# A change to a kernel

A Trainium2 kernel in raw Bass. Each change is traced through the code before it is run; then its result is given, and at the end why.

## The inputs

The reference program's inputs, by name, type and shape:

~~~text
x: float32 [32, 256, 256]
ctx_1024: float32 [32, 77, 256]
mask_BxS2_ik0: int32 [32, 77]
L0_xattn_w_attn: float32 [256, 768]
L0_xattn_b_attn: float32 [768]
L0_xattn_w_oproj: float32 [256, 256]
L0_xattn_b_oproj: float32 [256]
L0_xattn_w_fc: float32 [256, 1024]
L0_xattn_b_fc: float32 [1024]
L0_xattn_w_mproj: float32 [1024, 256]
L0_xattn_b_mproj: float32 [256]
L0_xattn_ln1_g: float32 [256]
L0_xattn_ln1_b: float32 [256]
L0_xattn_ln2_g: float32 [256]
L0_xattn_ln2_b: float32 [256]
L1_xattn_W1: float32 [256, 256]
L1_xattn_b1: float32 [256]
L1_xattn_W2: float32 [256, 256]
L1_xattn_b2: float32 [256]
~~~

## The kernel

This version passes the check below. Parts that the changes do not touch are left out, as marked.

~~~python
from contextlib import ExitStack
import numpy as np
import concourse.bass as bass
from concourse import mybir
ALU = mybir.AluOpType
ACT = mybir.ActivationFunctionType
F32 = mybir.dt.float32
BF16 = mybir.dt.bfloat16
F16 = mybir.dt.float16
I32 = mybir.dt.int32
AX_X = mybir.AxisListType.X
P = 128
B, S, D = 32, 256, 256
SE = 77
H, HD = 16, 16
F = 4 * D
KC = D // P
TB = S // P
FC = F // P
QH = 4
# ... lines 21 to 26 left out
ROW_MASK = SLOTS * HD
ROW_SELF = ROW_MASK + 2
ROW_CROSS = ROW_SELF + 2
ROWS = ROW_CROSS + 2
COL_Q, COL_K, COL_C = 0, S, 2 * S
COLS = 2 * S + SE
GROUPS = 2
GH = H // GROUPS
SELF0, SELF1, CROSS = 0, QH * S, QH * S + QH * P
QUAD_COLS = CROSS + QH * S
V_PARTS = 3
HV = V_PARTS * HD + 1
HALF_UNITS = QH * 2
UNITS = TB * HALF_UNITS
# ... lines 41 to 47 stand in the diff
        self.n, self.half, self.par = n, half, par
def wait(eng, sem, value):
    if not (isinstance(value, int) and value <= 0):
        eng.wait_ge(sem, value)
def build(nc, x, xT, ctx_t, ctxT, mask, w_qk, b_qk, w_v, b_v, w_o, b_o, w_fc, b_fc, w_m, b_m,
          g1, be1, g2, be2, w1T, b1, w2T, b2, out):
    ctx = ExitStack()
    with ctx:
        def sb(name, shape, dt=F32):
            return ctx.enter_context(nc.sbuf_tensor(name, shape, dt))
        def bank(name):
            return ctx.enter_context(nc.psum_tensor(name, [P, 512], F32))
        def sem(name):
            return ctx.enter_context(nc.semaphore(name))
        parts_dram = nc.dram_tensor("parts_scratch", (3, P, GROUPS, COLS), BF16, kind="Internal").ap()
        mask_dram = nc.dram_tensor("mask_scratch", (B, 2, SE), BF16, kind="Internal").ap()
# ... lines 64 to 73 left out
        bv2, bo2, bm2, b22 = (sb(n, [P, TB, D]) for n in ("bv2", "bo2", "bm2", "b22"))
# ... lines 75 to 85 left out
        xTs = [sb(f"xTs{p}", [P, KC, S]) for p in range(2)]
        cTs = [sb(f"cTs{p}", [P, KC, SE]) for p in range(2)]
# ... lines 88 to 90 left out
        stack = [sb(f"stack{p}", [ROWS, H, COLS], BF16) for p in range(2)]
# ... lines 92 to 94 left out
        v_f = sb("v_f", [P, 3, D])
# ... lines 96 to 99 left out
        mT = sb("mT", [4 * H, S], BF16)
        pf = [sb(f"pf{p}", [P, QUAD_COLS]) for p in range(2)]
        ph = [sb(f"ph{p}", [P, QUAD_COLS], F16) for p in range(2)]
        pl = [sb(f"pl{p}", [P, QUAD_COLS], F16) for p in range(2)]
        osum = sb("osum", [P, UNITS, HD])
        rden = sb("rden", [P, UNITS])
        onorm = sb("onorm", [P, UNITS, HD])
        att = sb("att", [P, TB, H, HD])
# ... lines 108 to 117 left out
        nb = sb("nb", [P, TB, D])
        hid = sb("hid", [P, FC, S])
        z = y
        h1 = sb("h1", [P, TB, D])
# ... lines 122 to 124 left out
        p2 = sb("p2", [P, TB, SE])
        den2 = sb("den2", [P, TB])
        rden2 = sb("rden2", [P, TB])
        p2T = sb("p2T", [SE, S])
        x2 = sb("x2", [P, TB, D])
        x2T = sb("x2T", [P, KC, S])
        x2b = n1
# ... lines 132 to 138 stand in the diff
        const_pool = sem("const_pool")
        const_dve = sem("const_dve")
        const_dma = sem("const_dma")
        mask_in = sem("mask_in")
# ... lines 143 to 145 left out
        max_in = [sem("max_in0"), sem("max_in1")]
# ... lines 147 to 149 left out
        qk_evac = sem("qk_evac")
        qk_hi, qk_rest, qk_mid, qk_low = (sem(n) for n in ("qk_hi", "qk_rest", "qk_mid", "qk_low"))
        v_ready = sem("v_ready")
        v_evac = sem("v_evac")
        v_hi, v_rest, v_mid, v_low = (sem(n) for n in ("v_hi", "v_rest", "v_mid", "v_low"))
        s_ready = sem("s_ready")
        s_done = sem("s_done")
# ... lines 157 to 159 left out
        mt_evac = sem("mt_evac")
        t_ready = sem("t_ready")
        t_done = sem("t_done")
        causal_done = sem("causal_done")
        ph_self = sem("ph_self")
        ph_cross = sem("ph_cross")
        pl_self = sem("pl_self")
        pl_cross = sem("pl_cross")
        pv_ready = sem("pv_ready")
        rden_ready = sem("rden_ready")
        pv_evac = sem("pv_evac")
        onorm_ready = sem("onorm_ready")
        att_ready = sem("att_ready")
        gc0_ready = sem("gc0_ready")
# ... lines 174 to 197 left out
        def run(eng, body):
            def python_body(i):
                body(i, lambda n: Seq(n, n // 2, n % 2) if 0 <= n < B else None)
            for i in range(-2, 2):
                python_body(i)
            with eng.Fori(0, (B - 4) // 2) as j:
                for u in range(2):
# ... lines 205 to 212 stand in the diff
        def _(sp):
            def load_x(s):
                sp.dma_start(xTs[s.par][:, :, :], xT[s.n]).then_inc(x_in[s.par], 16)
                sp.dma_start(cTs[s.par][:, :, :], ctxT[s.n]).then_inc(x_in[s.par], 16)
            sp.dma_start(mask_i[:, :], mask[:, :]).then_inc(mask_in, 16)
            sp.dma_start(xTs[0][:, :, :], xT[0]).then_inc(x_in[0], 16)
            sp.dma_start(cTs[0][:, :, :], ctxT[0]).then_inc(x_in[0], 16)
            loads = [(wqk[:, :, :, :, :], w_qk), (bqk[:, :, :], b_qk), (wv[:, :, :], w_v)]
            loads += [(t[:, b, :], v.partition_broadcast(P)) for t, v in ((bv2, b_v), (bo2, b_o), (bm2, b_m), (b22, b2))
# ... lines 222 to 225 left out
            for dst, src in loads:
                sp.dma_start(dst, src).then_inc(w_in, 16)
# ... lines 228 to 241 left out
            def stack_reads(s):
# ... lines 243 to 248 left out
                src = parts_dram.rearrange("a (d h) g c -> (a d) (h g) c", d=HD)
                done = 0
                for rows, parts in ((0, 3), (3, 2), (5, 1)):
                    sp.dma_start(st[rows * HD:(rows + parts) * HD, :, COL_Q:COL_Q + S],
                                 src[0:parts * HD, :, COL_Q:COL_Q + S]).then_inc(stack_in[s.par], 16)
                    done += 1
                for slot, part in enumerate(K_PARTS):
                    sp.dma_start(st[slot * HD:(slot + 1) * HD, :, COL_K:COLS],
                                 src[part * HD:(part + 1) * HD, :, COL_K:COLS]).then_inc(stack_in[s.par], 16)
                    done += 1
                assert done == MAIN_READS
            def body(i, at):
                c, a, b, q = seqs(i, at)
                if q and (i is None or q.n >= 2):
                    sp.wait_ge(v_ready, 2 * (q.n - 1))
                    load_x(q)
                if a:
                    wait(sp, gc1_ready, 5 * (a.n - 1))
                    wait(sp, xb_ready, a.n - 1)
# ... lines 268 to 273 stand in the diff
                    sp.wait_ge(qk_low, b.n + 1)
# ... lines 275 to 285 stand in the diff
                    sp.wait_ge(o_ready, c.n + 1)
                    sp.dma_start(out[c.n], o_sb[:, :, :]).then_inc(out_done[c.par], 16)
            run(sp, body)
            for p in range(2):
                sp.wait_ge(out_done[p], 16 * (B // 2))
        @block.tensor
        def _(pe):
# ... lines 293 to 295 left out
            pe.wait_ge(const_dma, 16 * N_CONST_DMA)
            def numerators(s, q, banks):
                st = stack[s.par]
                if q == 0 and 0 in banks:
# ... lines 300 to 308 stand in the diff
                    for e, h4 in enumerate(heads):
                        h = QH * q + h4
                        first, last = e == 0, e == len(heads) - 1
                        if n < 2:
                            mm = nc.tensor.matmul(t[:, e * S:(e + 1) * S], st[0:ROWS, h, COL_K:COL_K + P],
                                                  st[0:ROWS, h, COL_Q:COL_Q + S], start=first, stop=last,
                                                  skip_group_check=True)
                        elif n == 2:
                            mm = nc.tensor.matmul(t[:, e * P:(e + 1) * P], st[0:ROWS, h, COL_K + P:COL_K + S],
                                                  st[0:ROWS, h, COL_Q + P:COL_Q + S], start=first, stop=last,
                                                  skip_group_check=True)
                        else:
                            mm = nc.tensor.matmul(t[0:SE, e * S:(e + 1) * S], st[0:ROWS, h, COL_C:COLS],
                                                  st[0:ROWS, h, COL_Q:COL_Q + S], start=first, stop=last,
                                                  skip_group_check=True)
                    mm.then_inc(t_ready, 1)
            def products(s, q, qb):
                qn = 4 * s.n + q
                if qb == 0:
                    pe.wait_ge(pl_self, qn + 1)
                    pe.wait_ge(pl_cross, qn + 1)
                if q == 0 and qb == 0:
                    pe.wait_ge(v_hi, s.n + 1)
                    pe.wait_ge(v_mid, s.n + 1)
# ... lines 333 to 339 stand in the diff
                        u = 2 * h4 + e
                        if e == 0:
                            blocks = [(0, P, SELF0 + h4 * S + qb * P)]
                            if qb == 1:
                                blocks.append((1, P, SELF1 + h4 * P))
                        else:
# ... lines 346 to 352 stand in the diff
                mm.then_inc(pv_ready, 1)
            def row_scores(s, banks):
                st = stack[s.par]
                R = ROW_SELF
# ... lines 357 to 365 stand in the diff
                        o = t[:, :].rearrange("p (a c) -> p a c", a=2)
                        nc.tensor.matmul(o[:, :, P:S], identb[:, :], causal[:, 0:2, :], start=True, stop=False,
                                         skip_group_check=True)
                        for a in range(2):
                            h = 2 * m + a
                            mm = nc.tensor.matmul(o[:, a, :], st[0:R, h, COL_Q + P:COL_Q + S],
                                                  st[0:R, h, COL_K:COL_K + S], start=False, stop=a == 1,
                                                  skip_group_check=True)
                    elif m < 12:
# ... lines 375 to 377 left out
                        for a in range(4):
                            h = 4 * (m - 8) + a
                            mm = nc.tensor.matmul(o[:, a, :], st[0:R, h, COL_Q:COL_Q + P],
                                                  st[0:R, h, COL_K:COL_K + P], start=False, stop=a == 3,
                                                  skip_group_check=True)
                    else:
                        qb, run_ = divmod(m - 12, 3)
                        heads = range(CROSS_RUN * run_, min(CROSS_RUN * run_ + CROSS_RUN, H))
                        for a, h in enumerate(heads):
                            mm = nc.tensor.matmul(t[:, a * SE:(a + 1) * SE], st[0:R, h, COL_Q + qb * P:COL_Q + (qb + 1) * P],
                                                  st[0:R, h, COL_C:COLS], start=a == 0, stop=a == len(heads) - 1,
                                                  skip_group_check=True)
                    mm.then_inc(s_ready, 1)
            def max_transposes(s):
# ... lines 392 to 405 stand in the diff
                for k in range(KC):
                    if t < 2:
                        mm = nc.tensor.matmul(ga[:, t * D:(t + 1) * D], xTs[s.par][:, k, t * P:(t + 1) * P], wv[:, k, :],
                                              start=t == 0 and k == 0, stop=k == KC - 1, skip_group_check=True)
                    else:
                        mm = nc.tensor.matmul(ga[0:SE, 0:D], cTs[s.par][:, k, :], wv[:, k, :], start=k == 0,
                                              stop=k == KC - 1)
                if t > 0:
                    mm.then_inc(v_ready, 1)
            def queries(s, step, g):
                if g == 0:
                    if step == 0:
                        pe.wait_ge(x_in[s.par], 32 * (s.half + 1))
                        wait(pe, qk_evac, 6 * s.n)
# ... lines 420 to 428 stand in the diff
                if g == GROUPS - 1:
                    mm.then_inc(qk_ready, 1)
            def into_gc1(s, use):
                wait(pe, gc1_evac, 5 * s.n + use)
            def transposes(src, dst):
                for k in range(KC):
                    for t in range(TB):
                        mm = nc.tensor.transpose(dst[:, k * S + t * P:k * S + (t + 1) * P],
                                                 src[:, t, k * P:(k + 1) * P], ident[:, :])
                return mm
            def by_token(dst, lhs, rhs, t):
                for k in range(KC):
                    mm = nc.tensor.matmul(dst[:, t * D:(t + 1) * D], lhs[:, k, t * P:(t + 1) * P], rhs[:, k, :],
                                          start=t == 0 and k == 0, stop=k == KC - 1, skip_group_check=True)
                return mm
            def up(s, j, e):
                dst = (gc[0], ga)[j % 2]
# ... lines 446 to 453 left out
                for k in range(KC):
                    mm = nc.tensor.matmul(dst[:, e * S:(e + 1) * S], wfc[:, k, f * P:(f + 1) * P], nT[:, k, :],
# ... lines 456 to 458 left out
            def down(s, j, e):
# ... lines 460 to 464 left out
                for t in range(TB):
                    mm = nc.tensor.matmul(gc[1][:, t * D:(t + 1) * D], hid[:, f, t * P:(t + 1) * P], wm[:, f, :],
# ... lines 467 to 469 left out
            def scores2(s, t):
# ... lines 471 to 473 left out
                for k in range(KC):
                    mm = nc.tensor.matmul(gc[0][:, t * SE:(t + 1) * SE], hT[:, k, t * P:(t + 1) * P], cTt[s.par][:, k, :],
# ... lines 476 to 478 left out
            def relu_in(s, f):
                if f == 0:
                    pe.wait_ge(gc1_evac, 5 * s.n + 4)
                for k in range(KC):
                    mm = nc.tensor.matmul(gc[0][:, f * S:(f + 1) * S], w1s[:, k, f * P:(f + 1) * P], x2T[:, k, :],
# ... lines 484 to 502 left out
            def numerator2_transposes(s):
                pe.wait_ge(p2_ready, 2 * s.n + 2)
                into_gc1(s, 2)
                for t in range(TB):
                    mm = nc.tensor.transpose(gc[1][0:SE, t * P:(t + 1) * P], p2[:, t, :], ident[:, :])
                mm.then_inc(gc1_ready, 1)
            def products2(s):
                pe.wait_ge(gc1_evac, 5 * s.n + 3)
                for t in range(TB):
                    mm = nc.tensor.matmul(gc[0][:, t * D:(t + 1) * D], p2T[:, t * P:(t + 1) * P], ct[s.par][:, :],
# ... lines 513 to 518 left out
            def relu_out(s, t):
# ... lines 520 to 522 left out
                mm = by_token(gc[1], r2T, w2s, t)
                if t == TB - 1:
                    mm.then_inc(gc1_ready, 1)
            def body(i, at):
                c, a, b, q = seqs(i, at)
                def do(s, step, *args):
                    if s:
                        step(s, *args)
                do(a, row_scores, (0, 1, 2))
# ... lines 532 to 556 stand in the diff
                do(c, up, 3, 1)
                do(c, down, 2, 0)
                do(c, down, 2, 1)
                do(a, numerators, 0, (0,))
                do(c, down, 3, 0)
                do(a, numerators, 0, (1, 2))
                do(c, down, 3, 1)
                do(a, numerators, 0, (3, 4))
# ... lines 565 to 575 stand in the diff
                do(a, numerators, 2, (0,))
                do(c, scores2, 0)
# ... lines 578 to 590 stand in the diff
                do(c, products2)
                do(a, numerators, 3, (2, 3))
# ... lines 593 to 604 stand in the diff
        @block.scalar
        def _(act):
            act.wait_ge(w_in, 16 * N_LOADS)
            def exps(s, q, banks):
                qn = 4 * s.n + q
                if 0 in banks:
                    wait(act, pl_self, qn - 1)
                    wait(act, pl_cross, qn - 1)
                dst = pf[q % 2]
                places = ((P, SELF0), (P, SELF0 + 512), (P, SELF1), (SE, CROSS), (SE, CROSS + 512))
                for n in banks:
# ... lines 616 to 623 stand in the diff
                nc.scalar.activation(ph[q % 2][0:SE, CROSS:QUAD_COLS], pf[q % 2][0:SE, CROSS:QUAD_COLS],
                                     ACT.Copy).then_inc(ph_cross, 1)
            def queries_out(s, step):
# ... lines 627 to 633 stand in the diff
                                         bias=bqk[:, which, g:g + 1]).then_inc(qk_evac, 1)
            def gelu(s, j):
                act.wait_ge(up_ready, 4 * s.n + j + 1)
                if j == 0:
                    wait(act, gc1_ready, 5 * (s.n - 1) + 2)
                for e in range(2):
                    f = 2 * j + e
                    nc.scalar.activation(hid[:, f, :], (gc[0], ga)[j % 2][:, e * S:(e + 1) * S], ACT.Gelu_apprx_tanh,
                                         bias=bfc[:, f:f + 1]).then_inc(gelu_done, 1)
            def from_gc0(s, use, dst, src):
                act.wait_ge(gc0_ready, 6 * s.n + use)
                nc.scalar.activation(dst, src, ACT.Copy).then_inc(gc0_evac, 1)
            def from_gc1(s, use, dst, src):
                act.wait_ge(gc1_ready, 5 * s.n + use)
                nc.scalar.activation(dst, src, ACT.Copy).then_inc(gc1_evac, 1)
            def flat(t):
                return t[:, :, :].rearrange("p k s -> p (k s)")
            def body(i, at):
                c, a, b, q = seqs(i, at)
# ... lines 653 to 669 stand in the diff
                    exps(a, 1, (0,))
# ... lines 671 to 689 stand in the diff
                    wait(act, rden2_ready, c.n)
# ... lines 691 to 702 stand in the diff
                    from_gc1(c, 4, flat(x2T), gc[1][:, :])
                if a:
                    exps(a, 3, (4,))
                    high_cross(a, 3)
                if c:
                    act.wait_ge(gc0_ready, 6 * c.n + 6)
# ... lines 709 to 713 left out
        def _(dve):
# ... lines 715 to 720 left out
            v.tensor_scalar(mask_p[:, 0, :], mask_f[:, :], -99840.0 * HD ** 0.5, None, ALU.mult)
            v.tensor_scalar(mask_p[:, 1, :], mask_f[:, :], (NEG + 99840.0) * HD ** 0.5, None, ALU.mult).then_inc(const_dve, 1)
            v.memset(half_pow[:, :], -0.5).then_inc(const_dve, 1)
            v.memset(vp[:, :, :, V_PARTS * HD:HV], 1.0).then_inc(const_dve, 1)
            v.memset(v_f[:, 2, :], 0.0).then_inc(const_dve, 1)
            dve.wait_ge(w_in, 16 * N_LOADS)
            v.tensor_scalar(wo[:, :, :], wo[:, :, :], 0.5, None, ALU.mult).then_inc(const_dve, 1)
            dve.wait_ge(const_dve, N_CONST_DVE)
            dve.wait_ge(const_pool, N_CONST_POOL)
            def heads(t, blk=slice(0, 3)):
                return t[:, blk, :].rearrange("p b (h d) -> p (b h) d", d=HD)
            def part(k):
# ... lines 733 to 748 stand in the diff
                v.reciprocal(rden[:, units], o[:, :, V_PARTS * HD]).then_inc(rden_ready, 1)
                v.tensor_reduce(osum[:, units, :], o[:, :, 0:V_PARTS * HD].rearrange("p u (k d) -> p u d k", d=HD),
                                AX_X, ALU.add).then_inc(pv_evac, 1)
            def norm(s, q):
                qn = 4 * s.n + q
                dve.wait_ge(rden_ready, 2 * qn + 2)
                dve.wait_ge(pv_evac, 2 * qn + 2)
                wait(dve, att_ready, qn)
                r = rden[:, :]
                rb = bass.AP(r.tensor, r.offset, [[UNITS, P], [1, UNITS], [0, HD]])
                v.tensor_tensor(onorm[:, :, :], osum[:, :, :], rb, ALU.mult).then_inc(onorm_ready, 1)
                dve.wait_ge(onorm_ready, qn + 1)
                if q == 0:
                    wait(dve, gc0_ready, 6 * (s.n - 1) + 1)
                on = onorm[:, :, :].rearrange("p (t h a) d -> p a t h d", t=TB, a=2)
                for t in range(TB):
                    ins = v.tensor_tensor(att[:, t, QH * q:QH * q + QH, :], on[:, 0, t], on[:, 1, t], ALU.add)
                ins.then_inc(att_ready, 1)
            def row_max(s, banks):
                for m in banks:
# ... lines 769 to 775 stand in the diff
                        src, dst = t[:, :].rearrange("p (a c) -> p a c", a=4), mx[:, 0, 0, 4 * (m - 8):4 * (m - 7)]
                    else:
                        qb, run_ = divmod(m - 12, 3)
                        h0, h1_ = CROSS_RUN * run_, min(CROSS_RUN * run_ + CROSS_RUN, H)
                        src = t[:, 0:(h1_ - h0) * SE].rearrange("p (a c) -> p a c", c=SE)
                        dst = mx[:, qb, 1, h0:h1_]
                    v.tensor_reduce(dst, src, AX_X, ALU.max, negate=True).then_inc(s_done, 1)
            def max_parts(s):
                dve.wait_ge(s_done, S_BANKS * (s.n + 1))
                wait(dve, mt_ready, s.n)
                for t in range(TB):
                    ins = v.tensor_copy(mparts[:, t, :, 0, :], mx[:, t, :, :])
                ins.then_inc(m_hi, 1)
                dve.wait_ge(m_hi, s.n + 1)
                for t in range(TB):
                    ins = v.tensor_tensor(mparts[:, t, :, 1, :], mx[:, t, :, :], mparts[:, t, :, 0, :], ALU.subtract)
                ins.then_inc(m_low, 1)
            def layer_stats(s, src, ln):
# ... lines 794 to 800 left out
                v.tensor_scalar(ve[:, :], mv[:, :, 1], EPS, None, ALU.add).then_inc(ve_ready, 1)
            def layer_scale(s, src, gamma, ln):
                for t in range(TB):
                    v.scalar_tensor_tensor(scaled[:, t, :], src[:, t, :], mv[:, t, 0:1], gamma[:, :],
                                           ALU.subtract, ALU.mult).then_inc(scaled_ready, 1)
            def layer_out(s, dst, beta, ln, done):
                dve.wait_ge(scaled_ready, 4 * s.n + 2 * ln + 2)
                dve.wait_ge(rstd_ready, 2 * s.n + ln + 1)
                for t in range(TB):
                    v.scalar_tensor_tensor(dst[:, t, :], scaled[:, t, :], rstd[:, t:t + 1], beta[:, :],
                                           ALU.mult, ALU.add).then_inc(done, 1)
            def both(t):
                return t[:, :, :].rearrange("p t d -> p (t d)")
# ... lines 814 to 820 stand in the diff
                    v.tensor_tensor(both(y), gc[1][:, :], both(xb), ALU.add).then_inc(gc1_evac, 1)
                    dve.wait_ge(gc1_evac, 5 * c.n + 1)
                    layer_stats(c, y, 0)
                    dve.wait_ge(mv_ready, 4 * c.n + 2)
# ... lines 825 to 842 stand in the diff
                    dve.wait_ge(qk_rest, b.n + 1)
                    v.tensor_copy(qk_p[:, 1, :, :], qk_r[:, :, :]).then_inc(qk_mid, 1)
                if c:
                    dve.wait_ge(gc1_ready, 5 * c.n + 2)
                    dve.wait_ge(nb_ready, c.n + 1)
                    v.tensor_tensor(both(z), gc[1][:, :], both(nb), ALU.add).then_inc(gc1_evac, 1)
                    dve.wait_ge(gc1_evac, 5 * c.n + 2)
                    layer_stats(c, z, 1)
                    dve.wait_ge(mv_ready, 4 * c.n + 4)
                    layer_scale(c, z, g2s, 1)
# ... lines 853 to 858 stand in the diff
                    v.tensor_reduce(nm[:, :], gc[0][:, 0:TB * SE].rearrange("p (t c) -> p t c", t=TB), AX_X, ALU.max,
                                    negate=True).then_inc(nm_raw, 1)
# ... lines 861 to 879 stand in the diff
                    dve.wait_ge(rden2_ready, c.n + 1)
                    dve.wait_ge(gc0_ready, 6 * c.n + 5)
                    for t in range(TB):
                        v.scalar_tensor_tensor(x2[:, t, :], gc[0][:, t * D:(t + 1) * D], rden2[:, t:t + 1], h1[:, t, :],
                                               ALU.mult, ALU.add).then_inc(x2_ready, 1)
# ... lines 885 to 897 stand in the diff
                    wait(dve, out_done[1 - c.par], 16 * (c.half + c.par))
# ... lines 899 to 907 stand in the diff
            g = nc.gpsimd
            g.memset(ident[:, :], 0.0).then_inc(const_pool, 1)
            g.memset(identb[:, :], 0.0).then_inc(const_pool, 1)
# ... lines 911 to 921 left out
            def carry(q):
                g.tensor_tensor(ptick[:, 2 + q:3 + q], ptick[:, 0:1], ptick[:, 1:2], ALU.add)
            def clear_masked(s, q):
                pool.wait_ge(t_done, T_BANKS * s.n + 5 * q + 3)
                carry(q)
                d0 = pf[q % 2][:, SELF0:SELF1].rearrange("p (h c) -> p h c", h=QH)[:, :, 0:P]
                d1 = pf[q % 2][:, SELF1:CROSS].rearrange("p (h c) -> p h c", h=QH)
                for d in (d0, d1):
                    g.affine_select(out=d, in_=d, compare_op=ALU.is_ge, fill=0.0, base=0,
                                    pattern=[[0, QH], [1, P]], channel_multiplier=-1).then_inc(causal_done, 1)
            def low_cross(s, q):
                qn = 4 * s.n + q
# ... lines 934 to 939 stand in the diff
                return vp[:, :, :, k * HD:(k + 1) * HD].rearrange("p b h d -> p (b h) d")
            def body(i, at):
                c, a, b, q = seqs(i, at)
# ... lines 943 to 945 left out
                if a:
                    pool.wait_ge(v_hi, a.n + 1)
                    wait(pool, v_mid, a.n)
                    g.tensor_tensor(heads(v_r), heads(v_f), part(0), ALU.subtract).then_inc(v_rest, 1)
# ... lines 950 to 952 left out
                if c:
                    pool.wait_ge(n_ready, 2 * c.n + 2)
                    wait(pool, gc1_evac, 5 * (c.n - 1) + 2)
                    g.tensor_tensor(nb[:, :, :], n1[:, :, :], bm2[:, :, :], ALU.add).then_inc(nb_ready, 1)
# ... lines 957 to 966 left out
                    g.tensor_tensor(rstd[:, :], ve[:, :], half_pow[:, :], ALU.pow).then_inc(rstd_ready, 1)
                if a:
                    low_cross(a, 0)
# ... lines 970 to 976 stand in the diff
                    g.tensor_tensor(x2b[:, :, :], x2[:, :, :], b22[:, :, :], ALU.add).then_inc(x2b_ready, 1)
# ... lines 978 to 983 stand in the diff
            run(pool, body)
N_LOADS = 22
N_CONST_DMA = 2 * (2 * 2 + 4 * 2) + 1
# ... lines 987 to 1037 left out
~~~

## The check

Each version is built for the chip and then run in the instruction-level simulator with its race detector on. The run must end, and the outputs must be finite and agree with the reference within bounds. A version can fail by a data race, a semaphore race, a deadlock, NaN or inf, wrong values, a read of memory that it has not written, or a refusal by the build. The simulator fills memory that was never written with NaN and refuses most reads of bytes that still belong to an earlier tile. The race detector takes semaphore waits and drains, with what follows from them, as order. Queue order serves between TensorE's matmuls and transposes, except in the row-tile case below; on another engine it does not order a compute instruction's write after an earlier compute instruction's read, whatever the distance. It also counts as data races, when nothing orders them, two engines on one PSUM bank and 32-partition quadrant, reads included; two matmuls from different row tiles of one tiling mode into one bank and quadrant; and two Pool instructions in which different Q7 cores both read or both write the same 16 partitions, the cores being counted from each operand's start partition. A wait on an engine's compute instruction covers its earlier compute instructions. Most reads of SBUF or PSUM bytes last written under another tensor's name are refused, padding included.

## Change 1, to the kernel above

~~~diff
--- before.py
+++ after.py
@@ -41,7 +41,7 @@
 CROSS_RUN = 6
 S_BANKS = 8 + 4 + 2 * 3
 T_BANKS = 5 * QUADS
-SC_BANKS = 4
+SC_BANKS = 3
 MAIN_READS = 9
 class Seq:
     def __init__(self, n, half, par):
@@ -132,7 +132,7 @@
         r2T = sb("r2T", [P, KC, S])
         o_sb = sb("o_sb", [P, TB, D])
         scb = [bank(f"score_bank{n}") for n in range(SC_BANKS)]
-        ob = bank("o_bank")
+        ob = [bank("o_bank0"), bank("o_bank1")]
         ga = bank("ga_bank")
         gc = [bank("gc_bank0"), bank("gc_bank1")]
         w_in = sem("w_in")
@@ -205,8 +205,8 @@
                     body(None, lambda k, u=u: Seq(2 * j + (2 + u + k), j + (2 + u + k) // 2, (u + k) % 2))
             for i in range(B - 2, B + 1):
                 python_body(i)
-        def score_bank(s, k):
-            return scb[(k + (S_BANKS + T_BANKS) * s.par) % SC_BANKS]
+        def score_bank(k):
+            return scb[k % SC_BANKS]
         def seqs(i, at):
             return [at(k if i is None else i + k) for k in (-1, 0, 1, 2)]
         @block.sync
@@ -268,6 +268,11 @@
                     sp.dma_start(xt[a.par][:, :, :], x[a.n]).then_inc(tok_in[a.par], 16)
                     sp.dma_start(ct[a.par][:, :], ctx_t[a.n]).then_inc(tok_in[a.par], 16)
                     sp.dma_start(cTt[a.par][:, :, :], ctxT[a.n]).then_inc(tok_in[a.par], 16)
+                if a:
+                    sp.wait_ge(mt_evac, a.n + 1)
+                    for r in range(4):
+                        sp.dma_start(stack[a.par][ROW_SELF + r:ROW_SELF + r + 1, :, COL_Q:COL_Q + S],
+                                     mT[r * H:(r + 1) * H, :]).then_inc(max_in[a.par], 16)
                 if b:
                     sp.wait_ge(qk_hi, b.n + 1)
                     sp.wait_ge(qk_mid, b.n + 1)
@@ -275,11 +280,6 @@
                     if a:
                         sp.wait_ge(stack_in[a.par], 16 * (MAIN_READS + 1) * (a.half + 1))
                     sp.dma_start(parts_dram.rearrange("a p g c -> p a g c"), qk_p[:, :, :, :]).then_inc(parts_out, 16)
-                if a:
-                    sp.wait_ge(mt_evac, a.n + 1)
-                    for r in range(4):
-                        sp.dma_start(stack[a.par][ROW_SELF + r:ROW_SELF + r + 1, :, COL_Q:COL_Q + S],
-                                     mT[r * H:(r + 1) * H, :]).then_inc(max_in[a.par], 16)
                 if b:
                     stack_reads(b)
                 if c:
@@ -300,9 +300,10 @@
                     pe.wait_ge(max_in[s.par], 64 * (s.half + 1))
                 for n in banks:
                     m = 5 * q + n
-                    t = score_bank(s, S_BANKS + m)
+                    t = score_bank(S_BANKS + m)
                     if m < SC_BANKS:
-                        pe.wait_ge(s_done, S_BANKS * s.n + S_BANKS - SC_BANKS + m + 1)
+                        last = max(k for k in range(S_BANKS) if (S_BANKS + m - k) % SC_BANKS == 0)
+                        pe.wait_ge(s_done, S_BANKS * s.n + last + 1)
                     else:
                         pe.wait_ge(t_done, T_BANKS * s.n + m - SC_BANKS + 1)
                     heads = {0: (0, 1), 1: (2, 3), 2: (0, 1, 2, 3), 3: (0, 1), 4: (2, 3)}[n]
@@ -333,7 +334,7 @@
                     pe.wait_ge(v_low, s.n + 1)
                     pe.wait_ge(mt_evac, s.n + 1)
                 else:
-                    pe.wait_ge(pv_evac, 2 * qn + qb)
+                    wait(pe, pv_evac, 2 * (qn - 1) + qb + 1)
                 first = True
                 for h4 in range(QH):
                     for e in range(2):
@@ -346,7 +347,7 @@
                             blocks = [(2, SE, CROSS + h4 * S + qb * P)]
                         for blk, rows, col in blocks:
                             for w in (ph[q % 2], pl[q % 2]):
-                                mm = nc.tensor.matmul(ob[:, u * HV:(u + 1) * HV], w[0:rows, col:col + P],
+                                mm = nc.tensor.matmul(ob[qb][:, u * HV:(u + 1) * HV], w[0:rows, col:col + P],
                                                       vp[0:rows, blk, QH * q + h4, :],
                                                       start=first, stop=False, skip_group_check=True)
                                 first = False
@@ -357,9 +358,10 @@
                 for m in banks:
                     if m == 0:
                         pe.wait_ge(stack_in[s.par], 16 * (MAIN_READS + 1) * (s.half + 1))
-                    t = score_bank(s, m)
+                    t = score_bank(m)
                     if m < SC_BANKS:
-                        wait(pe, t_done, T_BANKS * (s.n - 1) + T_BANKS - SC_BANKS + m + 1)
+                        last = max(k for k in range(T_BANKS) if (S_BANKS + k) % SC_BANKS == m)
+                        wait(pe, t_done, T_BANKS * (s.n - 1) + last + 1)
                     else:
                         pe.wait_ge(s_done, S_BANKS * s.n + m - SC_BANKS + 1)
                     if m < 8:
@@ -392,14 +394,14 @@
                 pe.wait_ge(m_low, s.n + 1)
                 wait(pe, pv_evac, 8 * s.n)
                 for t in range(TB):
-                    mm = nc.tensor.matmul(ob[0:4 * H, t * P:(t + 1) * P],
+                    mm = nc.tensor.matmul(ob[0][0:4 * H, t * P:(t + 1) * P],
                                           mparts[:, t, :, :, :].rearrange("p a b h -> p (a b h)"), identb[:, :],
                                           start=t == 0, stop=True, skip_group_check=True)
                 mm.then_inc(mt_ready, 1)
             def values(s, t):
                 if t == 0:
                     pe.wait_ge(x_in[s.par], 32 * (s.half + 1))
-                    pe.wait_ge(qk_evac, min(6 * s.n + 10, 6 * B) if isinstance(s.n, int) else 6 * s.n + 10)
+                    pe.wait_ge(qk_evac, min(6 * s.n + 8, 6 * B) if isinstance(s.n, int) else 6 * s.n + 8)
                     wait(pe, gelu_done, 8 * (s.n - 1))
                 if t == 2:
                     pe.wait_ge(v_evac, 2 * s.n + 1)
@@ -420,9 +422,8 @@
                         wait(pe, gelu_done, 8 * (s.n - 2))
                     else:
                         pe.wait_ge(qk_evac, 6 * s.n + 2 * step)
-                        if step == 2:
-                            wait(pe, v_evac, 2 * s.n)
-                which, src, width = ((0, xTs, S), (1, xTs, S), (1, cTs, SE))[step]
+                        wait(pe, v_evac, 2 * s.n)
+                which, src, width = ((1, xTs, S), (0, xTs, S), (1, cTs, SE))[step]
                 for k in range(KC):
                     mm = nc.tensor.matmul(ga[:, g * width:(g + 1) * width], wqk[:, k, which, g, :], src[s.par][:, k, :],
                                           start=g == 0 and k == 0, stop=k == KC - 1, skip_group_check=True)
@@ -532,25 +533,29 @@
                 do(c, att_transposes)
                 do(a, row_scores, (3, 4))
                 do(c, output_projection)
+                do(b, queries, 1, 0)
+                do(b, queries, 1, 1)
+                do(a, row_scores, (5,))
                 do(b, queries, 2, 0)
                 do(b, queries, 2, 1)
-                do(a, row_scores, (5, 6, 7, 8))
+                do(a, row_scores, (6, 7))
                 do(c, n_transposes)
-                do(a, row_scores, (9, 10))
+                do(a, row_scores, (8, 9))
                 do(c, up, 0, 0)
-                do(a, row_scores, (11, 12))
+                do(a, row_scores, (10, 11))
                 do(c, up, 0, 1)
-                do(a, row_scores, (13,))
+                do(a, row_scores, (12,))
                 do(c, up, 1, 0)
-                do(a, row_scores, (14, 15))
+                do(a, row_scores, (13, 14))
                 do(c, up, 1, 1)
+                do(a, row_scores, (15,))
+                do(c, down, 0, 0)
                 do(a, row_scores, (16,))
-                do(c, down, 0, 0)
+                do(c, down, 0, 1)
                 do(a, row_scores, (17,))
-                do(c, down, 0, 1)
                 do(c, up, 2, 0)
+                do(c, up, 2, 1)
                 do(a, max_transposes)
-                do(c, up, 2, 1)
                 do(c, down, 1, 0)
                 do(c, down, 1, 1)
                 do(c, up, 3, 0)
@@ -565,11 +570,10 @@
                 do(q, queries, 0, 0)
                 do(a, numerators, 1, (0,))
                 do(q, queries, 0, 1)
-                do(a, numerators, 1, (1,))
-                do(q, queries, 1, 0)
-                do(a, numerators, 1, (2,))
-                do(q, queries, 1, 1)
+                do(a, numerators, 1, (1, 2))
+                do(b, values, 0)
                 do(a, numerators, 1, (3,))
+                do(b, values, 1)
                 do(c, h_transposes)
                 do(a, numerators, 1, (4,))
                 do(a, products, 0, 0)
@@ -578,13 +582,11 @@
                 do(c, scores2, 1)
                 do(a, numerators, 2, (1,))
                 do(a, products, 0, 1)
-                do(a, numerators, 2, (2,))
-                do(b, values, 0)
-                do(a, numerators, 2, (3,))
-                do(a, products, 1, 0)
+                do(a, numerators, 2, (2, 3))
+                do(b, values, 2)
                 do(c, numerator2_transposes)
                 do(a, numerators, 2, (4,))
-                do(b, values, 1)
+                do(a, products, 1, 0)
                 do(a, numerators, 3, (0,))
                 do(a, products, 1, 1)
                 do(a, numerators, 3, (1,))
@@ -593,12 +595,11 @@
                 do(a, products, 2, 0)
                 do(c, x2_transposes)
                 do(a, numerators, 3, (4,))
-                do(b, values, 2)
                 do(a, products, 2, 1)
                 do(c, relu_in, 0)
                 do(c, relu_in, 1)
+                do(c, relu_out, 0)
                 do(a, products, 3, 0)
-                do(c, relu_out, 0)
                 do(c, relu_out, 1)
                 do(a, products, 3, 1)
             run(pe, body)
@@ -616,8 +617,13 @@
                     rows, col = places[n]
                     m = 5 * q + n
                     act.wait_ge(t_ready, T_BANKS * s.n + m + 1)
-                    nc.scalar.activation(dst[0:rows, col:col + 512], score_bank(s, S_BANKS + m)[0:rows, :], ACT.Exp,
+                    nc.scalar.activation(dst[0:rows, col:col + 512], score_bank(S_BANKS + m)[0:rows, :], ACT.Exp,
                                          scale=HD ** -0.5).then_inc(t_done, 1)
+            def high_self(s, q):
+                qn = 4 * s.n + q
+                wait(act, pv_ready, 2 * (qn - 1))
+                act.wait_ge(causal_done, 2 * qn + 2)
+                nc.scalar.activation(ph[q % 2][:, 0:CROSS], pf[q % 2][:, 0:CROSS], ACT.Copy).then_inc(ph_self, 1)
             def high_cross(s, q):
                 wait(act, pv_ready, 2 * (4 * s.n + q - 1))
                 act.wait_ge(t_done, T_BANKS * s.n + 5 * q + 5)
@@ -627,7 +633,7 @@
                 if step == 0:
                     wait(act, qk_hi, s.n)
                     wait(act, qk_rest, s.n)
-                which, col, width = ((0, COL_Q, S), (1, COL_K, S), (1, COL_C, SE))[step]
+                which, col, width = ((1, COL_K, S), (0, COL_Q, S), (1, COL_C, SE))[step]
                 act.wait_ge(qk_ready, 3 * s.n + step + 1)
                 for g in range(GROUPS):
                     nc.scalar.activation(qk_f[:, g, col:col + width], ga[:, g * width:(g + 1) * width], ACT.Identity,
@@ -653,17 +659,18 @@
                 if c:
                     from_gc0(c, 1, flat(attT), gc[0][:, :])
                 if b:
+                    queries_out(b, 1)
                     queries_out(b, 2)
                 if c:
                     from_gc0(c, 2, flat(nT), gc[0][:, :])
                     gelu(c, 0)
                     gelu(c, 1)
+                    gelu(c, 2)
                 if a:
                     act.wait_ge(mt_ready, a.n + 1)
                     wait(act, max_in[1 - a.par], 64 * (a.half + a.par))
-                    nc.scalar.activation(mT[:, :], ob[0:4 * H, 0:S], ACT.Copy).then_inc(mt_evac, 1)
-                if c:
-                    gelu(c, 2)
+                    nc.scalar.activation(mT[:, :], ob[0][0:4 * H, 0:S], ACT.Copy).then_inc(mt_evac, 1)
+                if c:
                     gelu(c, 3)
                 if a:
                     exps(a, 0, range(5))
@@ -671,19 +678,16 @@
                 if q:
                     queries_out(q, 0)
                 if a:
+                    high_self(a, 0)
                     exps(a, 1, (1,))
                     high_cross(a, 0)
-                    exps(a, 1, (2,))
-                if q:
-                    queries_out(q, 1)
-                if a:
-                    exps(a, 1, (3,))
+                    exps(a, 1, (2, 3))
                 if c:
                     from_gc0(c, 3, flat(hT), gc[0][:, :])
                 if a:
                     exps(a, 1, (4,))
                     high_cross(a, 1)
-                    exps(a, 2, (0, 1, 2))
+                    exps(a, 2, (0, 1, 2, 3))
                 if c:
                     act.wait_ge(nm_ready, c.n + 1)
                     wait(act, gc1_ready, 5 * (c.n - 1) + 3)
@@ -691,12 +695,10 @@
                     for t in range(TB):
                         nc.scalar.activation(p2[:, t, :], gc[0][:, t * SE:(t + 1) * SE], ACT.Exp, scale=D ** -0.5,
                                              bias=nms[:, t:t + 1], accum_out=den2[:, t:t + 1]).then_inc(p2_ready, 1)
-                if a:
-                    exps(a, 2, (3,))
-                if c:
                     from_gc1(c, 3, p2T[:, :], gc[1][0:SE, 0:S])
                 if a:
                     exps(a, 2, (4,))
+                    high_self(a, 2)
                     high_cross(a, 2)
                     exps(a, 3, (0, 1, 2, 3))
                 if c:
@@ -733,16 +735,17 @@
                 return vp[:, :, :, k * HD:(k + 1) * HD].rearrange("p b h d -> p (b h) d")
             def split_self(s, q):
                 qn = 4 * s.n + q
-                wait(dve, pv_ready, 2 * (qn - 1))
-                dve.wait_ge(causal_done, 2 * qn + 2)
-                v.tensor_copy(ph[q % 2][:, 0:CROSS], pf[q % 2][:, 0:CROSS]).then_inc(ph_self, 1)
+                if q % 2:
+                    wait(dve, pv_ready, 2 * (qn - 1))
+                    dve.wait_ge(causal_done, 2 * qn + 2)
+                    v.tensor_copy(ph[q % 2][:, 0:CROSS], pf[q % 2][:, 0:CROSS]).then_inc(ph_self, 1)
                 dve.wait_ge(ph_self, qn + 1)
                 v.tensor_tensor(pl[q % 2][:, 0:CROSS], pf[q % 2][:, 0:CROSS], ph[q % 2][:, 0:CROSS],
                                 ALU.subtract).then_inc(pl_self, 1)
             def add_parts(s, q, qb):
                 n = 2 * (4 * s.n + q) + qb
                 units = slice(qb * HALF_UNITS, (qb + 1) * HALF_UNITS)
-                o = ob[:, 0:HALF_UNITS * HV].rearrange("p (u c) -> p u c", c=HV)
+                o = ob[qb][:, 0:HALF_UNITS * HV].rearrange("p (u c) -> p u c", c=HV)
                 dve.wait_ge(pv_ready, n + 1)
                 if qb == 0:
                     wait(dve, onorm_ready, 4 * s.n + q)
@@ -769,7 +772,7 @@
                     dve.wait_ge(s_ready, S_BANKS * s.n + m + 1)
                     if m == 0:
                         wait(dve, m_low, s.n)
-                    t = score_bank(s, m)
+                    t = score_bank(m)
                     if m < 8:
                         src, dst = t[:, :].rearrange("p (a c) -> p a c", a=2), mx[:, 1, 0, 2 * m:2 * m + 2]
                     elif m < 12:
@@ -814,7 +817,8 @@
             def body(i, at):
                 c, a, b, q = seqs(i, at)
                 if a:
-                    row_max(a, range(0, 5))
+                    row_max(a, range(0, 2))
+                    row_max(a, range(2, 5))
                 if c:
                     dve.wait_ge(gc1_ready, 5 * c.n + 1)
                     dve.wait_ge(xb_ready, c.n + 1)
@@ -825,18 +829,17 @@
                     layer_scale(c, y, g1s, 0)
                     layer_out(c, n1, be1s, 0, n_ready)
                 if a:
-                    row_max(a, range(5, 9))
+                    row_max(a, range(5, 10))
                     dve.wait_ge(v_evac, 2 * a.n + 2)
                     wait(dve, pv_ready, 8 * a.n)
                     v.tensor_copy(part(0), heads(v_f)).then_inc(v_hi, 1)
-                    row_max(a, range(9, 13))
+                    row_max(a, range(10, S_BANKS))
+                    max_parts(a)
                 if b:
                     dve.wait_ge(qk_evac, 6 * (b.n + 1))
                     wait(dve, parts_out, 16 * b.n)
                     v.tensor_copy(qk_p[:, 0, :, :], qk_f[:, :, :]).then_inc(qk_hi, 1)
                 if a:
-                    row_max(a, range(13, S_BANKS))
-                    max_parts(a)
                     dve.wait_ge(v_rest, a.n + 1)
                     v.tensor_copy(part(1), heads(v_r)).then_inc(v_mid, 1)
                 if b:
@@ -853,6 +856,13 @@
                     layer_out(c, h1, be2s, 1, h_ready)
                 if a:
                     split_self(a, 0)
+                if b:
+                    dve.wait_ge(v_ready, 2 * b.n + 1)
+                    wait(dve, v_rest, b.n)
+                    wait(dve, v_hi, b.n)
+                    v.tensor_tensor(both(v_f[:, 0:2, :]), ga[:, :], both(bv2), ALU.add).then_inc(v_evac, 1)
+                if a:
+                    add_parts(a, 0, 0)
                     split_self(a, 1)
                 if c:
                     dve.wait_ge(gc0_ready, 6 * c.n + 4)
@@ -861,19 +871,14 @@
                     dve.wait_ge(nm_raw, c.n + 1)
                     v.tensor_scalar(nms[:, :], nm[:, :], D ** -0.5, None, ALU.mult).then_inc(nm_ready, 1)
                 if a:
-                    add_parts(a, 0, 0)
                     add_parts(a, 0, 1)
-                    norm(a, 0)
+                if b:
+                    dve.wait_ge(v_ready, 2 * b.n + 2)
+                    v.tensor_tensor(v_f[0:SE, 2, :], ga[0:SE, 0:D], bv2[0:SE, 0, :], ALU.add).then_inc(v_evac, 1)
+                if a:
                     add_parts(a, 1, 0)
+                    add_parts(a, 1, 1)
                     split_self(a, 2)
-                if b:
-                    dve.wait_ge(v_ready, 2 * b.n + 1)
-                    wait(dve, v_rest, b.n)
-                    wait(dve, v_hi, b.n)
-                    v.tensor_tensor(both(v_f[:, 0:2, :]), ga[:, :], both(bv2), ALU.add).then_inc(v_evac, 1)
-                if a:
-                    add_parts(a, 1, 1)
-                    norm(a, 1)
                 if c:
                     dve.wait_ge(p2_ready, 2 * c.n + 2)
                     v.reciprocal(rden2[:, :], den2[:, :]).then_inc(rden2_ready, 1)
@@ -885,13 +890,10 @@
                 if a:
                     add_parts(a, 2, 0)
                     split_self(a, 3)
-                if b:
-                    dve.wait_ge(v_ready, 2 * b.n + 2)
-                    v.tensor_tensor(v_f[0:SE, 2, :], ga[0:SE, 0:D], bv2[0:SE, 0, :], ALU.add).then_inc(v_evac, 1)
-                if a:
                     add_parts(a, 2, 1)
-                    norm(a, 2)
                     add_parts(a, 3, 0)
+                    add_parts(a, 3, 1)
+                    norm(a, 3)
                 if c:
                     dve.wait_ge(gc1_ready, 5 * c.n + 5)
                     dve.wait_ge(x2b_ready, c.n + 1)
@@ -899,9 +901,6 @@
                     v.tensor_tensor(both(o_sb), gc[1][:, :], both(x2b), ALU.add).then_inc(gc1_evac, 1)
                     dve.wait_ge(gc1_evac, 5 * c.n + 5)
                     v.memset(tick[:, 3:4], 0.0).then_inc(o_ready, 1)
-                if a:
-                    add_parts(a, 3, 1)
-                    norm(a, 3)
             run(dve, body)
         @block.gpsimd
         def _(pool):
@@ -934,6 +933,21 @@
                 pool.wait_ge(ph_cross, qn + 1)
                 g.tensor_tensor(pl[q % 2][0:SE, CROSS:QUAD_COLS], pf[q % 2][0:SE, CROSS:QUAD_COLS],
                                 ph[q % 2][0:SE, CROSS:QUAD_COLS], ALU.subtract).then_inc(pl_cross, 1)
+            def norm(s, q):
+                qn = 4 * s.n + q
+                pool.wait_ge(rden_ready, 2 * qn + 2)
+                pool.wait_ge(pv_evac, 2 * qn + 2)
+                wait(pool, att_ready, qn)
+                r = rden[:, :]
+                rb = bass.AP(r.tensor, r.offset, [[UNITS, P], [1, UNITS], [0, HD]])
+                g.tensor_tensor(onorm[:, :, :], osum[:, :, :], rb, ALU.mult).then_inc(onorm_ready, 1)
+                pool.wait_ge(onorm_ready, qn + 1)
+                if q == 0:
+                    wait(pool, gc0_ready, 6 * (s.n - 1) + 1)
+                on = onorm[:, :, :].rearrange("p (t h a) d -> p a t h d", t=TB, a=2)
+                for t in range(TB):
+                    ins = g.tensor_tensor(att[:, t, QH * q:QH * q + QH, :], on[:, 0, t], on[:, 1, t], ALU.add)
+                ins.then_inc(att_ready, 1)
             def heads(t):
                 return t[:, :, :].rearrange("p b (h d) -> p (b h) d", d=HD)
             def part(k):
@@ -970,7 +984,9 @@
                     clear_masked(a, 1)
                     low_cross(a, 1)
                     clear_masked(a, 2)
+                    norm(a, 0)
                     low_cross(a, 2)
+                    norm(a, 1)
                 if c:
                     pool.wait_ge(x2_ready, 2 * c.n + 2)
                     wait(pool, gc1_evac, 5 * c.n)
@@ -978,6 +994,7 @@
                 if a:
                     clear_masked(a, 3)
                     low_cross(a, 3)
+                    norm(a, 2)
                     pool.wait_ge(tok_in[a.par], 48 * (a.half + 1))
                     wait(pool, gc1_evac, 5 * (a.n - 1) + 1)
                     g.tensor_tensor(xb[:, :, :], xt[a.par][:, :, :], bo2[:, :, :], ALU.add).then_inc(xb_ready, 1)
~~~

### Trace

1. The diff, in its order.
- `SC_BANKS` 4→3; `ob` becomes two banks; `score_bank(k)` is `k % 3` with no parity.
- SP: the four mT→stack copies move before the qk parts copy.
- PE: new `last` waits in `numerators` and `row_scores`. `products` writes `ob[qb]` with a new `pv_evac` wait. `max_transposes` uses `ob[0]`. `values` waits `qk_evac` +8. The `queries` steps are reordered (K, Q, cross). The call order is new.
- ACT: new `high_self` (writes ph, increments `ph_self`) for q = 0 and 2; `queries_out` reordered; gelu 2 before mT.
- DVE: `split_self` copies only for odd q; `add_parts` reads `ob[qb]`; body reordered; only `norm(a, 3)` stays.
- Pool: `norm` for q = 0, 1, 2 (onorm, att, `onorm_ready`, `att_ready`).

2. PSUM: 3 + 2 + 1 + 2 = 8 banks of 2 KiB, all that a partition has. A half of `products` fills 8 × 49 = 392 columns, inside one bank. This fits.

3. Score bank rotation: 18 row banks, then 20 numerator banks.
- Numerators m = 0, 1, 2 use banks 0, 1, 2. `last` over k < 18 gives 15, 16, 17, so the waits are `s_done` 18n+16, 17, 18. Later m waits `t_done` 20n+m-2.
- Next sequence, row banks 0, 1, 2: `last` gives k = 18, 19, 17, so the waits are `t_done` 20(n-1)+19, +20, +18. These are the true last users. At n = 0 the values are at most 0 and `wait` skips them.
- `last` is reassigned by `first, last = e == 0, ...` only after its wait. Every reuse is covered.

4. The `ob` banks.
- `wait(pe, pv_evac, 2 * (qn - 1) + qb + 1)`: at qn = 1, qb = 0 it is 1, so `add_parts(0,0)` has read `ob[0]`; at qb = 1 it is 2. At qn = 4, qb = 1 it is 8, all of sequence 0.
- `products(0,0)` waits `mt_evac`, and the transposes before it waited `pv_evac` 8n. No two engines meet on a bank.

5. The ga bank and qk counts. In iteration i, b = i+1 and q = i+2.
- `queries(b,1)` waits `qk_evac` 6b+2 and `v_evac` 2b; `queries(b,2)` waits 6b+4; `queries(q,0)` waits 6q = 6b+6. `values(b,0)` waits 6b+8, which includes q's step 0. The last b gets `min(..., 6 * B)`.
- `queries_out` and `queries` carry the same order `(1, COL_K), (0, COL_Q), (1, COL_C)`, so every part lands in its place.
- `queries_out(q,0)` still waits `qk_hi` and `qk_rest`. The wait lines of `up` are left out; the last ga use before it is still `queries(b,2)`, with the count 6b+6 unchanged.

6. SP order. `mt_evac` a+1 needs ACT's mT, which needs PE `max_transposes` and DVE `max_parts`. DVE now runs `max_parts` before `qk_hi`, and no part of that path needs b's parts copy. The stack row write follows `max_transposes(a)`, hence the earlier PE reads. `stack_reads(b)` still stands after that wait. No cycle.

7. Does the pipeline stall? DVE does row_max 0–4, then layer 0. PE issues row_scores 7 before `n_transposes`, needing `s_done` 5, which is met. Row 8 needs 6, from `row_max(5)` after the layer. `max_transposes` follows row 17 and `up(2,1)`; gelu 2 precedes mT on ACT and needs only that up. `add_parts(1,0)` waits `onorm_ready` 4n+1 from Pool `norm(0)`, behind `clear_masked(2)`, which needs exps 2 banks 0–2. PE issues those before `products(1,0)`. No cycle there.

8. `norm` across Pool and DVE. Do `onorm_ready` and `att_ready`, now raised by two engines, mix? Pool `norm(2)` ends with `att_ready` 4n+3; DVE `norm(3)` waits it before its own multiply. Pool `norm(0)` of the next sequence waits 4(n+1), raised by DVE. Increments and waits form one chain. osum and rden are rewritten only after `wait(dve, onorm_ready, 4 * s.n + q)`. Pool touches SBUF only, in the same partitions on input and output. This closes.

9. `ph_self` is now raised by two engines too: ACT for q = 0 and 2, DVE for q = 1 and 3. DVE `split_self(1)` does `v.tensor_copy(ph[1]...).then_inc(ph_self, 1)`, then `dve.wait_ge(ph_self, qn + 1)`. With n = 0 the wait is 2, meant as ACT's q = 0 plus DVE's q = 1. Can ACT's q = 2 increment arrive instead?
- `high_self(0, 2)` waits `pv_ready` 2·(2-1) = 2 (both halves of `products` 0) and `causal_done` 6.
- `products` 0 needs `pl_self` 1 and `pl_cross` 1, both of q = 0, and `pv_evac` at most 0 at qb = 1. None needs `split_self(1)`.
- `causal_done` 6 is Pool `clear_masked(2)`, after `low_cross(1)`, which waits `ph_cross` from ACT. `clear_masked(2)` waits `t_done` 13. None comes from DVE's q = 1 copy.

10. Other paths from that copy to ACT.
- Before `high_self(2)`, ACT runs exps 2, which waits `pl_self` and `pl_cross` qn-1 = 1: q = 0 only.
- PE reaches `numerators` 2 bank 4 after `values(b,2)`, which waits `v_evac` 2b+1. DVE raises that before `add_parts(0,0)`, hence before `split_self(1)`.
- In a middle trip `act.wait_ge(nm_ready, c.n + 1)` orders it: DVE raises `nm_ready` after `split_self(1)`. That wait stands under `if c:`. At i = 0, a.n = 0 and `at(-1)` is None, so it is not emitted. `numerator2_transposes(c)`, on PE before numerators 2 bank 4, is missing as well.

So in the first sequence ACT's q = 2 increment and DVE's q = 1 increment are unordered. The wait for 2 can be met by ACT 0 + ACT 2 as well as by ACT 0 + DVE 1.

11. Consequence. The DVE page of the Trainium skill says that a same-engine read after write needs a semaphore; here that semaphore is `ph_self`. If ACT's q = 2 increment fills the count, the subtract can read ph[1] before the copy has landed. The first defect is the semaphore itself; the data hazard follows from it.

12. The other `ph_self` waits. q = 0 next sequence: ACT's exps depend on PE numerators issued after `products(3,1)`, which waited `pl_self` of q = 3, so DVE's q = 3 copy is ordered before. q = 2: DVE raises q = 3 only after its own wait for 4n+3. Only q = 1 of sequence 0 is open.

13. Weighing. Banks, rotation, ga, SP order and `norm` close. The `ph_self` fault stands on every schedule as missing order, in the first iteration with a sequence in role a. Forecast: a semaphore race on `ph_self`, between ACT's `high_self(0, 2)` and DVE's `split_self(0, 1)`; a data race on ph[1] is the less likely first report.

Verdict before the run: it fails with a semaphore race (chance of passing: 12 in 100).

### Result

The version failed with a semaphore race.

~~~text
SemaphoreRace: Activation (I-3614) increments semaphore 137:ph_self from 2 to 3 and is not ordered after DVE (I-4510)'s wait for it >= 2, which can be met by DVE (I-4508) (incremented it to 2) and also by this update: on hardware the wait may pass after either.
~~~

## Trying a fix

Steps 9 and 10 found this. I-3614 is `high_self(0, 2)`, which makes `ph_self` 3; I-4508 and I-4510 are the copy and wait of `split_self(0, 1)`. ACT must first see `pl_self` at `qn`, which DVE raises after that wait; `onorm_ready` and `att_ready` already have such an order.

~~~diff
--- before.py
+++ after.py
@@ -623,4 +623,5 @@
                 qn = 4 * s.n + q
                 wait(act, pv_ready, 2 * (qn - 1))
+                wait(act, pl_self, qn)
                 act.wait_ge(causal_done, 2 * qn + 2)
                 nc.scalar.activation(ph[q % 2][:, 0:CROSS], pf[q % 2][:, 0:CROSS], ACT.Copy).then_inc(ph_self, 1)
~~~

Only DVE raises `pl_self`, after its wait on `ph_self`, so each ACT increment now follows the wait of the quad before. The new risk is a deadlock: ACT at q = 2 needs `split_self(1)`, which needs `clear_masked(1)`, values of b and `products(0, 0)`. PE issues both of those before numerators 2 bank 4, and the ACT work they need comes earlier. A hidden second fault behind left-out lines is the main remaining doubt. Chance of passing: 85 in 100.

The patched version passed the check.

The run confirms the added order and shows no deadlock or second fault in the simulator; the patched version was not run on a chip. The patch cures the fault. It gives up one overlap: in sequence 0 ACT's copy for q = 2 can no longer run before DVE's subtract for q = 1. A wait there for `ph_self` itself at `qn` would also serve, since the increment would follow those that DVE's wait counted.

## Why change 1 failed

Where every increment adds 1, as on `ph_self`, an increment that a `wait_ge` did not count has to be ordered after that wait, or after the increments it counted. The message names both updates that can meet the wait. Before the change only DVE raised `ph_self`, so its own order protected these lines.

A chip is exposed too. The message says the wait may pass after either update, and the Trainium skill says that consecutive DVE instructions do not make a read after write safe. The subtract could then read stale ph[1]; how often is not run.

The trace in hindsight. Steps 9 and 10 decided it: two engines raising one semaphore, and the `nm_ready` wait absent in sequence 0. Step 12 is false in "`products(3,1)`, which waited `pl_self` of q = 3": that wait stands under `if qb == 0:`, so `products(3,0)` makes it; the order claimed still holds. Step 5 left `up` open because its wait lines are left out; the patched version, which keeps all of that, settles it for the check only, along with the banks, rotation, SP order and the shared `onorm_ready` and `att_ready`. Step 13's data race on ph[1] was not reported first, and the repair orders that too.

To carry over. When part of a counted step moves to a second engine but both raise the same semaphore, check for each wait that the other engine's next increment is ordered after it, or after the increments it counted. Do so also in the first trip, where waits under `if c:` are not emitted.
